# A change to a kernel

A Trainium2 kernel in Tile for eight cores. Each change is traced through the code before it is run; then its result is given, and at the end why.

## The inputs

From the reference program:

~~~python
kernel_name = 'mk_conv_preact_d2_conv_nchw512_6dc32e'
_drawn_inputs = setup_float32
def setup_float32(seed: int = 0):
    np.random.seed(seed)
    _w = jnp.asarray
    def _rec_inputs():
        import jax
        import jax.numpy as jnp
        _gk = jax.random.key(0)
        x = -9.26e-05 + 0.9999 * jax.random.normal(jax.random.fold_in(_gk, 1), (32, 512, 48, 48), jnp.float32)
        return x
    x = _rec_inputs()
    def _L0_conv_setup():
        import jax, jax.numpy as jnp
        import numpy as np
        K = 3
        M = 4
        key = jax.random.key(0)
        ks = jax.random.split(key, 10)
        N, C, H, W = (32, 512, 48, 48)
        Cm = C // M
        P = 512
        sc = 0.05
        x = jax.random.normal(ks[0], (N, C, H, W), jnp.float32)
        Wc = jax.random.normal(ks[1], (Cm, C), jnp.float32) * sc
        bc = jax.random.normal(ks[2], (Cm,), jnp.float32) * sc
        Wkk = jax.random.normal(ks[3], (K * K,), jnp.float32) * sc
        bkk = jax.random.normal(ks[4], (K * K,), jnp.float32) * sc
        Wck = jax.random.normal(ks[5], (Cm, 2), jnp.float32) * sc
        bck = jax.random.normal(ks[6], (Cm,), jnp.float32) * sc
        b_ad = jax.random.normal(ks[7], (Cm,), jnp.float32) * sc
        Wf = jax.random.normal(ks[8], (P, Cm), jnp.float32) * sc
        bf = jax.random.normal(ks[9], (P,), jnp.float32) * sc
        return {'x': x, 'Wc': Wc, 'bc': bc, 'Wkk': Wkk, 'bkk': bkk, 'Wck': Wck, 'bck': bck, 'b_ad': b_ad, 'Wf': Wf, 'bf': bf}
    _L0_conv_all = _L0_conv_setup()
    _L0_conv_in = {k: v for k, v in _L0_conv_all.items() if k in ('Wc', 'bc', 'Wkk', 'bkk', 'Wck', 'bck', 'b_ad', 'Wf', 'bf', )}
    del _L0_conv_all
    def _L1_conv_setup():
        import jax, jax.numpy as jnp
        import numpy as np
        key = jax.random.key(0)
        k1, k2 = jax.random.split(key)
        B, Cin, Cout, K, H, W = (32, 16, 16, 3, 256, 256)
        x = jax.random.normal(k1, (1, B * Cin, H, W), dtype=jnp.float32)
        kernels = jax.random.normal(k2, (B * Cout, Cin, K, K), dtype=jnp.float32)
        return {'x': x, 'kernels': kernels, 'batch_size': B}
    _L1_conv_all = _L1_conv_setup()
    _L1_conv_in = {k: v for k, v in _L1_conv_all.items() if k in ('kernels', )}
    del _L1_conv_all
    return {
        "x": x,
        "L0_conv_Wc": _L0_conv_in["Wc"],
        "L0_conv_bc": _L0_conv_in["bc"],
        "L0_conv_Wkk": _L0_conv_in["Wkk"],
        "L0_conv_bkk": _L0_conv_in["bkk"],
        "L0_conv_Wck": _L0_conv_in["Wck"],
        "L0_conv_bck": _L0_conv_in["bck"],
        "L0_conv_b_ad": _L0_conv_in["b_ad"],
        "L0_conv_Wf": _L0_conv_in["Wf"],
        "L0_conv_bf": _L0_conv_in["bf"],
        "L1_conv_kernels": _L1_conv_in["kernels"],
    }
def setup_float32(seed=0):
    import zlib
    import numpy as np
    out = dict(_drawn_inputs(seed))
    spreads = {}
    factors = {'L0_conv_bc': 8.0,
     'L0_conv_Wkk': 64.0,
     'L0_conv_bkk': 27.782,
     'L0_conv_b_ad': 44.279,
     'L0_conv_bf': 24.515}
    for name, (base, spread) in spreads.items():
        noise = np.random.default_rng([zlib.crc32(name.encode()), seed]).standard_normal(out[name].shape)
        drawn = base * np.exp(spread * noise) if base else spread * noise
        out[name] = jnp.asarray(drawn.astype(out[name].dtype))
    for name, factor in factors.items():
        out[name] = (out[name] * factor).astype(out[name].dtype)
    return out
def setup_inputs():
    return {k: jnp.asarray(v).astype(jnp.bfloat16) for k, v in setup_float32(0).items()}
~~~

## The kernel

This version passes the check below.

~~~python
import concourse.bass as bass
import concourse.tile as tile
from concourse import mybir
from concourse.libnrt import (
    PhysicalAddress,
    get_dma_mask_from_physical,
    logical_to_physical_core_id,
)
BF = mybir.dt.bfloat16
F32 = mybir.dt.float32
ALU = mybir.AluOpType
ACT = mybir.ActivationFunctionType
AX = mybir.AxisListType
ENG = mybir.EngineType
NS = 4
NB = 4
HW = 2304
CH = [(0, 10), (10, 10), (20, 10), (30, 10), (40, 8)]
TAPS = [(-1, -1), (-1, 0), (-1, 1), (0, -1), (0, 1), (1, -1), (1, 0), (1, 1), (0, 0)]
def pieces(s, b):
    if b > 1:
        return ((0, 3),)
    return ((0, 1), (1, 2), (2, 3))
def input_shard_spec():
    return {"x": (("core_a", "core_b", "hbm"), None, None, None)}
def _select(nc, t, pattern, conds, base_val):
    nc.gpsimd.memset(t, base_val)
    for base, mult, steps in conds:
        nc.gpsimd.affine_select(t, t, [[s, n] for s, n in zip(steps, pattern)], ALU.is_ge, 0.0, base=base,
                                channel_multiplier=mult)
def kernel(tc, ins, outs):
    nc = tc.nc
    out = outs[0]
    x = ins["x"]
    from contextlib import ExitStack
    with ExitStack() as es:
        wp = es.enter_context(tc.sbuf_pool(name="wts", bufs=1))
        xp = es.enter_context(tc.sbuf_pool(name="xp", bufs=1))
        sp = es.enter_context(tc.sbuf_pool(name="work", bufs=1))
        st = es.enter_context(tc.sbuf_pool(name="stat", bufs=2))
        rp = es.enter_context(tc.sbuf_pool(name="recv", bufs=1))
        su = es.enter_context(tc.sbuf_pool(name="setup", bufs=1))
        psA = psL = es.enter_context(tc.psum_pool(name="psA", bufs=6))
        psS = es.enter_context(tc.psum_pool(name="psS", bufs=2))
        slots = [[rp.tile([128, HW], BF, name=f"slot{c}_{i}") for i in range(2)] for c in range(1, 8)]
        _compute(tc, nc, ins, x, wp, xp, sp, st, su, psA, psL, psS, out, slots)
def _compute(tc, nc, ins, x, wp, xp, sp, st, su, psA, psL, psS, out, slots, exchange=True):
        X = [[xp.tile([128, HW], BF, name=f"X{s}_{b}") for b in range(NB)] for s in range(NS)]
        def load(s):
            for b in range(NB):
                nc.sync.dma_start(X[s][b][:], x[s, b * 128:(b + 1) * 128].rearrange("c h w -> c (h w)"))
        ones_f = wp.tile([128, 1], F32, name="ones_f")
        nc.vector.memset(ones_f[:], 1.0)
        warm = wp.tile([128, 1], F32, name="warm")
        nc.scalar.activation(warm[:], ones_f[:], ACT.Abs_reciprocal_sqrt)
        wc_sb = su.tile([128, 512], BF, name="wc_sb")
        for b in range(NB):
            for lo, hi in (((0, 768), (768, HW)) if b == 0 else ((0, HW),)):
                nc.sync.dma_start(X[0][b][:, lo:hi],
                                  x[0, b * 128:(b + 1) * 128].rearrange("c h w -> c (h w)")[:, lo:hi])
            if b == 1:
                nc.sync.dma_start(wc_sb[:], ins["L0_conv_Wc"][:, :])
        wf_sb = su.tile([128, 4, 128], BF, name="wf_sb")
        nc.sync.dma_start(wf_sb[:], ins["L0_conv_Wf"].rearrange("(b p) c -> p b c", p=128))
        C = su.tile([12, 9], BF, name="C")
        V = su.tile([12, 128], BF, name="V")
        R = wp.tile([12, 9, 128], BF, name="R")
        with tc.manual_schedule(engines={ENG.Pool}):
            identb = wp.tile([128, 128], BF, name="identb")
            G16 = wp.tile([128, 8, 16], F32, name="G16")
            _select(nc, identb[:], [128], [(0, 1, [-1]), (0, -1, [1])], 1.0)
            _select(nc, C[:], [9], [(-1, 1, [-1]), (1, -1, [1])], 1.0)
            nc.gpsimd.affine_select(C[:], C[:], [[0, 9]], ALU.is_ge, 1.0, base=10, channel_multiplier=-1)
            _select(nc, G16[:], [8, 16], [(0, 1, [-16, 0]), (15, -1, [16, 0])], 1.0 / 16.0)
        with nc.allow_non_contiguous_dma("the columns of Wck"):
            wck = ins["L0_conv_Wck"].rearrange("o j -> j o")
            for k in (0, 10):
                nc.sync.dma_start(V[k:k + 1, :], wck[0:1, :])
            nc.sync.dma_start(V[1:10, :], wck[1:2, :].broadcast_to([9, 128]))
        nc.sync.dma_start(V[11:12, :], ins["L0_conv_bck"][:].unsqueeze(0))
        nc.sync.dma_start(C[0:1, :], ins["L0_conv_Wkk"][:].unsqueeze(0))
        nc.sync.dma_start(C[10:11, :], ins["L0_conv_bkk"][:].unsqueeze(0))
        vr = wp.tile([6, 128], BF, name="vr")
        nc.sync.dma_start(vr[0:1, :], ins["L0_conv_bc"][:].unsqueeze(0))
        nc.sync.dma_start(vr[1:2, :], ins["L0_conv_b_ad"][:].unsqueeze(0))
        nc.sync.dma_start(vr[2:6, :], ins["L0_conv_bf"].rearrange("(b p) -> b p", p=128))
        k_sb = su.tile([128, 4, 144], BF, name="k_sb")
        nc.sync.dma_start(k_sb[:], ins["L1_conv_kernels"].rearrange("(b p) i k l -> p b (i k l)", p=128))
        for s in range(1, NS):
            load(s)
        eps = wp.tile([128, 1], F32, name="eps")
        nc.vector.memset(eps[:], 1e-5)
        ones_r = wp.tile([1, 16], BF, name="ones_r")
        nc.vector.memset(ones_r[:], 1.0)
        Gn = wp.tile([128, 128], F32, name="Gn")
        bd = wp.tile([128, 4, 16], BF, name="bd")
        bd2 = su.tile([128, 4, 16], BF, name="bd2")
        s64 = wp.tile([128, 64], BF, name="s64")
        hm = wp.tile([128, 2], F32, name="hm")
        with tc.manual_schedule(engines={ENG.Pool}):
            nc.gpsimd.tensor_scalar(bd2[:], G16[:, 4:8, :], 16.0, None, op0=ALU.mult)
            nc.gpsimd.tensor_scalar(bd[:], G16[:, 0:4, :], 16.0, None, op0=ALU.mult)
            nc.gpsimd.tensor_tensor(bd[:], bd[:], bd2[:], ALU.add)
            fpad = [wp.tile([128, 50, 50], BF, name=f"fpad{i}") for i in range(2)]
            nc.gpsimd.memset(fpad[0][:, 0:50:49, :], 0.0)
            nc.gpsimd.memset(fpad[0][:, 1:49, 0:50:49], 0.0)
            nc.gpsimd.tensor_tensor(s64[:], identb[:, 0:64], identb[:, 64:128], ALU.add)
            nc.gpsimd.tensor_scalar(Gn[:], G16[:].rearrange("p a b -> p (a b)"), 1.0 / 2304.0, None, op0=ALU.mult)
            _select(nc, hm[:], [2], [(0, 1, [-64]), (63, -1, [64])], 1.0)
            nc.gpsimd.tensor_tensor(R[:], C[:].unsqueeze(2).broadcast_to([12, 9, 128]),
                                    V[:].unsqueeze(1).broadcast_to([12, 9, 128]), ALU.mult)
            KE = su.tile([128, 4, 9, 4, 16], BF, name="KE")
            for b in range(NB):
                kv = k_sb[:, b, :].rearrange("p (i t) -> p t i", t=9)
                nc.gpsimd.tensor_copy(KE[:, b], kv.unsqueeze(2).broadcast_to([128, 9, 4, 16]))
            nc.gpsimd.memset(fpad[1][:, 0:50:49, :], 0.0)
            nc.gpsimd.memset(fpad[1][:, 1:49, 0:50:49], 0.0)
        gsT = [wp.tile([12, 128], BF, name=f"gsT{i}") for i in range(2)]
        for g in gsT:
            nc.vector.memset(g[:], 1.0)
        vf = wp.tile([128, 6], F32, name="vf")
        bc, bad, bf = vf[:, 0:1], vf[:, 1:2], vf[:, 2:6]
        WcT = wp.tile([128, 4, 128], BF, name="WcT")
        WfT = wp.tile([128, 4, 128], BF, name="WfT")
        L1W = wp.tile([128, 4, 9, 64], BF, name="L1W")
        ksum = su.tile([128, 4, 16], BF, name="ksum")
        kse = su.tile([128, 4, 4, 16], BF, name="kse")
        KS2 = wp.tile([128, 4, 2, 64], BF, name="KS2")
        def transposes(pool, tag, src):
            pt = pool.tile([128, 4, 128], BF, name="pt", tag=tag)
            for b in range(NB):
                nc.tensor.transpose(pt[:, b, :], src[:, b, :], identb[:])
            return pt
        def setup_v():
            pv = psS.tile([128, 6], BF, name="pv", tag="S")
            nc.tensor.transpose(pv[:], vr[:], identb[0:6, 0:6])
            nc.vector.tensor_copy(vf[:], pv[:])
        def keep_warm(n, pool=psA, tag="A"):
            pw = pool.tile([128, 512], F32, name="pw", tag=tag)
            for _ in range(n):
                nc.tensor.matmul(pw[:, 0:128], identb[:], identb[:], start=True, stop=True)
        bdv = bd[:].rearrange("p g i -> p (g i)")
        order = [(dy + 1) * 3 + dx + 1 for (dy, dx) in TAPS]
        pas = {}
        def setup_l1_mm(b):
            pa = psL.tile([128, 8, 64], F32, name="pa", tag="A")
            pc = psS.tile([128, 64], F32, name="pc", tag="S")
            kv = KE[:, b].rearrange("p t g i -> p t (g i)")
            for t in range(9):
                for a in range(2):
                    dst = pc[64 * a:64 * a + 64, :] if t == 8 else pa[64 * a:64 * a + 64, t, :]
                    nc.tensor.matmul(dst, kv[:, order[t], :], identb[:, 64 * a:64 * a + 64], start=True, stop=True,
                                     tile_position=(0, 64 * a))
            pas[b] = (pa, pc)
        def setup_l1_ev(b):
            pa, pc = pas[b]
            nc.vector.tensor_tensor(L1W[:, b, 8, :], pc[:], bdv, ALU.mult)
            nc.vector.tensor_tensor(L1W[:, b, 0:8, :], pa[:], bdv.unsqueeze(1).broadcast_to([128, 8, 64]), ALU.mult)
        def setup_ks_sum():
            with nc.allow_low_precision("the bias matmul takes bf16 tap sums"):
                nc.vector.reduce_sum(ksum[:].rearrange("p b i -> p (b i)"),
                                     k_sb[:].rearrange("p b (i t) -> p (b i) t", t=9), axis=AX.X)
            nc.gpsimd.tensor_copy(kse[:], ksum[:].unsqueeze(2).broadcast_to([128, 4, 4, 16]))
        def setup_ks():
            pk = psL.tile([128, 4, 64], F32, name="pk", tag="A")
            for b in range(NB):
                for a in range(2):
                    nc.tensor.matmul(pk[64 * a:64 * a + 64, b, :], kse[:, b].rearrange("p g i -> p (g i)"),
                                     identb[:, 64 * a:64 * a + 64], start=True, stop=True, tile_position=(0, 64 * a))
            pas["ks"] = pk
        def setup_ks_ev():
            pk = pas["ks"]
            for a in range(2):
                nc.vector.scalar_tensor_tensor(KS2[:, :, a, :], pk[:], hm[:, a:a + 1],
                                               bdv.unsqueeze(1).broadcast_to([128, 4, 64]), ALU.mult, ALU.mult)
        G16f = G16[:].rearrange("p a b -> p (a b)")
        class S:
            pass
        def first():
            c = S()
            c.sv = st.tile([128, 4, 12], F32, name="sv")
            nc.vector.memset(c.sv[:, 1:4, 2:3], 0.0)
            norm_tiles(c)
            ops = [[op for _, op in maxops(c, X[0][b], b)] for b in range(NB)]
            pms = []
            def square(b, k, lo, hi):
                jk = sp.tile([128, HW], BF, name="jk0", tag="xpad", bufs=4)
                nc.scalar.activation(jk[:, 0:hi - lo], X[0][b][:, lo:hi], ACT.Square, scale=1.0 / 48.0,
                                     accum_out=c.sv[:, b, 1 + k:2 + k])
            def sums(b):
                pm = psS.tile([128, 128], F32, name="pm0", tag="S")[:]
                for q in range(18):
                    nc.tensor.matmul(pm, identb[:], X[0][b][:, q * 128:(q + 1) * 128], start=q == 0, stop=q == 17)
                pms.append(pm)
            def f_mm(bs, chunks):
                for i in chunks:
                    r0, nr = CH[i]
                    for b in bs:
                        nc.tensor.matmul(c.pA[i][:], c.Wcs[:, b, :], X[0][b][:, r0 * 48:(r0 + nr) * 48],
                                         start=b == 0, stop=b == NB - 1)
            square(0, 0, 0, 768)
            square(0, 1, 768, HW)
            sums(0)
            ops[0][0]()
            ops[0][1]()
            square(1, 0, 0, HW)
            sums(1)
            ops[1][0]()
            mean(c, pms[0], 0)
            ops[0][2]()
            ops[0][3]()
            ops[1][1]()
            ops[0][4]()
            ops[1][2]()
            mean(c, pms[1], 1)
            ops[1][3]()
            ops[1][4]()
            pt = transposes(psA, "A", wc_sb[:].rearrange("p (b c) -> p b c", b=4))
            square(2, 0, 0, HW)
            norm_first(c, 0, 2)
            sums(2)
            ops[2][0]()
            norm_b(c, 0, 2, pt)
            mean(c, pms[2], 2)
            sums(3)
            mean(c, pms[3], 3)
            ops[2][1]()
            square(3, 0, 0, HW)
            c.pA = [psA.tile([128, CH[i][1], 48], F32, name="pA", tag="A") for i in range(4)]
            f_mm((0, 1), (0, 1))
            norm_first(c, 2, 3)
            f_mm((0, 1), (2, 3))
            ops[3][0]()
            pw = transposes(psS, "S", wf_sb[:])
            nc.scalar.copy(WfT[:], pw[:])
            norm_b(c, 2, 3, pt)
            norm_first(c, 3, 4)
            f_mm((2,), (0, 1, 2, 3))
            ops[2][2]()
            norm_b(c, 3, 4, pt)
            setup_v()
            ops[3][1]()
            ops[2][3]()
            ops[3][2]()
            ops[2][4]()
            ops[3][3]()
            ops[3][4]()
            norm_max(c)
            nc.scalar.copy(WcT[:], pt[:])
            f_mm((3,), (0, 1, 2, 3))
            fbias(0, c)
            fconv_ev(0, c, 0, c.pA[0])
            r0, nr = CH[1]
            nc.vector.tensor_scalar(fpad[0][:, 1 + r0:1 + r0 + nr, 1:49], c.pA[1][:], c.fb[:], 0.0, op0=ALU.add,
                                    op1=ALU.max)
            c.pA.append(psA.tile([128, CH[4][1], 48], F32, name="pA", tag="A"))
            f_mm((0, 1), (4,))
            keep_warm(5, psS, "S")
            pooled(0, c)
            f_mm((2, 3), (4,))
            dynw(0, c, 0)
            dynw(0, c, 1, nc.scalar)
            dynw(0, c, 2)
            keep_warm(6, psS, "S")
            for i in (2, 3, 4):
                fconv_ev(0, c, i, c.pA[i])
            return c
        def mean_mm(c, s, b, q0=0, q1=18):
            if b == 0 and q0 == 0:
                c.pm = psS.tile([128, 3, 128], F32, name="pm3", tag="S")
            for q in range(q0, q1):
                nc.tensor.matmul(c.pm[:, b, :], identb[:], X[s][b][:, q * 128:(q + 1) * 128], start=q == 0,
                                 stop=q == 17)
        def mean(c, pm, b):
            jk2 = sp.tile([128, 128], BF, name="jk2", tag="jk2")
            nc.vector.tensor_scalar(jk2[:], pm, 1.0 / 2304.0, 0.0, op0=ALU.mult, op1=ALU.add,
                                    accum_out=c.sv[:, b, 0:1])
        def maxops(c, xt, b):
            src = xt[:].rearrange("p (a r w) -> p a (r w)", a=3, r=16)
            mx = sp.tile([128, 3, 384], BF, name="mx", bufs=2)
            def first():
                nc.vector.tensor_tensor(mx[:], src[:, :, 0:384], src[:, :, 384:768], ALU.max)
            def half(n):
                return lambda: nc.vector.tensor_tensor(mx[:, :, 0:n], mx[:, :, 0:n], mx[:, :, n:2 * n], ALU.max)
            def last():
                nc.vector.tensor_reduce(c.sv[:, b, 3:12], mx[:, :, 0:48].rearrange("p a (c w) -> p a c w", c=3),
                                        axis=AX.X, op=ALU.max)
            return [(0.67, first), (0.4, half(192)), (0.3, half(96)), (0.2, half(48)), (0.25, last)]
        def stats_tasks(s):
            c = S()
            c.sv = st.tile([128, 4, 12], F32, name="sv")
            c.sx = st.tile([128, 1], F32, name="sx")
            dve, act = [], []
            for b in range(NB):
                xt = X[s][b]
                for k in range(2):
                    def square(xt=xt, b=b, k=k):
                        jk = sp.tile([128, 1152], BF, name="jk", tag="jk")
                        nc.scalar.activation(jk[:], xt[:, k * 1152:(k + 1) * 1152], ACT.Square, scale=1.0 / 48.0,
                                             accum_out=c.sv[:, b, 1 + k:2 + k])
                    act.append((1.1, square))
                if b == 3:
                    for acc, k in ((c.sv[:, 3, 0:1], 0), (c.sx[:], 1)):
                        def vtotal(xt=xt, acc=acc, k=k):
                            mx = sp.tile([128, 3, 384], BF, name="mx", bufs=2)
                            nc.vector.tensor_scalar(mx[:].rearrange("p a j -> p (a j)"),
                                                    xt[:, k * 1152:(k + 1) * 1152], 1.0 / 2304.0, 0.0, op0=ALU.mult,
                                                    op1=ALU.add, accum_out=acc)
                        if s == 1:
                            dve.append((1.3, vtotal))
                            continue
                        def total(xt=xt, acc=acc, k=k):
                            jk = sp.tile([128, 1152], BF, name="jk", tag="jk")
                            nc.scalar.activation(jk[:], xt[:, k * 1152:(k + 1) * 1152], ACT.Copy, scale=1.0 / 2304.0,
                                                 accum_out=acc)
                        act.append((1.1, total))
                box = []
                def start(xt=xt, b=b, box=box):
                    box.extend(op for _, op in maxops(c, xt, b))
                    box[0]()
                dve.append((0.67, start))
                for i, us in ((1, 0.4), (2, 0.3), (3, 0.2), (4, 0.25)):
                    dve.append((us, lambda i=i, box=box: box[i]()))
            return c, dve, act
        def norm_tiles(c):
            c.gm = st.tile([128, 4, 3], F32, name="gm")
            c.cv = st.tile([128, 4, 10], BF, name="cv")
            c.nv = st.tile([128, 4], F32, name="nv")
            c.rstd = st.tile([128, 4], F32, name="rstd")
            c.nmb = st.tile([128, 2, 4], BF, name="nmb")
            c.Wcs = st.tile([128, 4, 128], BF, name="Wcs")
        def norm_a(c, b0, b1):
            bs = slice(b0, b1)
            gm, nv = c.gm[:, bs], c.nv[:, bs]
            pg = psS.tile([128, b1 - b0, 3], F32, name="pg", tag="S")
            nc.tensor.matmul(pg[:], G16f, c.sv[:, bs, 0:3], start=True, stop=True)
            nc.vector.tensor_copy(gm, pg[:])
            nc.vector.tensor_tensor(nv, gm[:, :, 0], gm[:, :, 0], ALU.mult)
            nc.vector.tensor_tensor(gm[:, :, 1], gm[:, :, 1], gm[:, :, 2], ALU.add)
            nc.vector.tensor_tensor(c.cv[:, bs, 0], c.sv[:, bs, 0], gm[:, :, 0], ALU.subtract)
            nc.vector.tensor_tensor(nv, nv, gm[:, :, 1], ALU.subtract)
            nc.scalar.activation(c.rstd[:, bs], nv, ACT.Abs_reciprocal_sqrt, scale=-1.0, bias=eps[:])
            nc.vector.tensor_scalar(c.nmb[:, 0, bs], gm[:, :, 0], -1.0, None, op0=ALU.mult)
        def norm_first(c, b0, b1):
            pg = psS.tile([128, b1 - b0, 3], F32, name="pg", tag="S")
            nc.tensor.matmul(pg[:], G16f, c.sv[:, b0:b1, 0:3], start=True, stop=True)
            nc.vector.tensor_copy(c.gm[:, b0:b1], pg[:])
            be = st.tile([128, b1 - b0], F32, name="be")
            nc.vector.tensor_scalar(be[:], pg[:, :, 2], eps[:], None, op0=ALU.add)
            for b in range(b0, b1):
                gm, nv = c.gm[:, b], c.nv[:, b:b + 1]
                nc.vector.scalar_tensor_tensor(nv, gm[:, 0:1], gm[:, 0:1], gm[:, 1:2], ALU.mult, ALU.subtract)
                nc.scalar.activation(c.rstd[:, b:b + 1], nv, ACT.Abs_reciprocal_sqrt, scale=-1.0,
                                     bias=be[:, b - b0:b - b0 + 1])
            bs = slice(b0, b1)
            nc.vector.tensor_tensor(c.cv[:, bs, 0], c.sv[:, bs, 0], c.gm[:, bs, 0], ALU.subtract)
            nc.vector.tensor_scalar(c.nmb[:, 0, bs], c.gm[:, bs, 0], -1.0, None, op0=ALU.mult)
        def norm_b(c, b0, b1, W):
            for b in range(b0, b1):
                nc.vector.tensor_scalar(c.Wcs[:, b, :], W[:, b, :], c.rstd[:, b:b + 1], None, op0=ALU.mult)
            nc.vector.scalar_tensor_tensor(c.nmb[:, 1, b0:b1], c.gm[:, b0:b1, 0], -1.0, c.nmb[:, 0, b0:b1], ALU.mult,
                                           ALU.subtract)
        def norm_max(c):
            nc.vector.tensor_tensor(c.cv[:, :, 1:10], c.sv[:, :, 3:12], c.gm[:, :, 0:1].broadcast_to([128, 4, 9]),
                                    ALU.subtract)
        def norm(c):
            norm_tiles(c)
            norm_a(c, 0, NB)
            norm_max(c)
            norm_b(c, 0, NB, WcT)
        def fbias(s, c):
            pf = psS.tile([128, 1], F32, name="pf", tag="S")
            for b in range(NB):
                for k in range(2):
                    nc.tensor.matmul(pf[:], c.Wcs[:, b, :], c.nmb[:, k, b:b + 1], start=(b == 0 and k == 0),
                                     stop=(b == NB - 1 and k == 1))
            c.fb = st.tile([128, 1], F32, name="fb")
            nc.vector.tensor_tensor(c.fb[:], pf[:], bc, ALU.add)
        def pooled(s, c):
            gT = gsT[s % 2]
            pq = psS.tile([128, 132], F32, name="pq", tag="S")
            for b in range(NB):
                nc.tensor.matmul(pq[0:10, 0:128], c.cv[:, b, :], c.Wcs[:, b, :], start=b == 0, stop=False)
            nc.tensor.matmul(pq[0:10, 0:128], ones_r[0:1, 0:10], vr[0:1, :], start=False, stop=True)
            nc.scalar.activation(gT[0:10, :], pq[0:10, 0:128], ACT.Relu)
        def fconv_mm(s, c, ci):
            r0, nr = CH[ci]
            pA = psA.tile([128, nr, 48], F32, name="pA", tag="A")
            for b in range(NB):
                nc.tensor.matmul(pA[:], c.Wcs[:, b, :], X[s][b][:, r0 * 48:(r0 + nr) * 48], start=b == 0,
                                 stop=b == NB - 1)
            return pA
        def fconv_ev(s, c, ci, pA):
            r0, nr = CH[ci]
            nc.scalar.activation(fpad[s % 2][:, 1 + r0:1 + r0 + nr, 1:49], pA[:], ACT.Relu, bias=c.fb[:])
        def dynw(s, c, t, eng=None):
            if t == 0:
                c.dW = st.tile([128, 9, 128], BF, name="dW", tag="dW", bufs=1)
            pd = psL.tile([128, 3, 128], F32, name="pd", tag="A")
            nc.tensor.matmul(pd[:], gsT[s % 2][:], R[:, 3 * t:3 * t + 3, :], start=True, stop=True)
            if eng is nc.scalar:
                nc.scalar.activation(c.dW[:, 3 * t:3 * t + 3, :], pd[:], ACT.Relu)
            else:
                nc.vector.tensor_scalar(c.dW[:, 3 * t:3 * t + 3, :], pd[:], 0.0, None, op0=ALU.max)
        SQ = (((0, 20), (20, 10), (30, 10), (40, 8)), ((0, 20), (20, 20), (40, 8)), ((0, 20), (20, 28)),
              ((0, 20), (20, 28)))
        def f1(s, c, b, i):
            r0, nr = CH[i]
            pX = psL.tile([128, nr, 48], F32, name="pX", tag="A")
            nc.tensor.matmul(pX[:], WfT[:, b, :], c.y[:, r0:r0 + nr, :], start=True, stop=True)
            nc.vector.scalar_tensor_tensor(
                c.xpad[b][:, 1 + r0:1 + r0 + nr, 1:49], pX[:], bf[:, b:b + 1],
                X[s][b][:, r0 * 48:(r0 + nr) * 48].rearrange("p (r w) -> p r w", w=48),
                ALU.add, ALU.add, accum_out=c.s1[b][:, i:i + 1])
        def sq(s, c, b, j):
            r0, nr = SQ[b][j]
            jk = sp.tile([128, nr, 48], BF, name="jk3", tag="jk")
            nc.scalar.activation(jk[:], c.xpad[b][:, 1 + r0:1 + r0 + nr, 1:49], ACT.Square,
                                 accum_out=c.s1[b][:, 5 + j:6 + j])
        def dyn_mm(s, c, i, between):
            r0, nr = CH[i]
            fp = fpad[s % 2]
            pA = psA.tile([128, nr, 48], F32, name="pY", tag="A")
            for t in range(9):
                dy, dx = t // 3, t % 3
                nc.tensor.matmul(pA[:], c.dW[:, t, :], fp[:, r0 + dy:r0 + dy + nr, dx:dx + 48], start=t == 0,
                                 stop=t == 8)
                if t == 5:
                    between()
            nc.scalar.activation(c.y[:, r0:r0 + nr, :], pA[:], ACT.Identity, bias=bad)
        def norm1_a(s, c, b):
            s1 = c.s1[b]
            pg1 = psS.tile([128, 9], F32, name="pg1", tag="S")
            e = 5 + len(SQ[b])
            nc.tensor.matmul(pg1[:, 0:e], Gn[:], s1[:, 0:e], start=True, stop=True)
            m1 = st.tile([128, 2], F32, name="m1")
            nc.vector.reduce_sum(m1[:, 0:1], pg1[:, 0:5], axis=AX.X)
            nc.vector.reduce_sum(m1[:, 1:2], pg1[:, 5:e], axis=AX.X)
            nv1 = st.tile([128, 1], F32, name="nv1")
            nc.vector.scalar_tensor_tensor(nv1[:], m1[:, 0:1], m1[:, 0:1], m1[:, 1:2], ALU.mult, ALU.subtract)
            xpad = c.xpad[b]
            nc.scalar.activation(xpad[:, 0:50:49, :], m1[:, 0:1].unsqueeze(2).broadcast_to([128, 2, 50]), ACT.Copy)
            r1 = st.tile([128, 1], F32, name="r1")
            nc.scalar.activation(r1[:], nv1[:], ACT.Abs_reciprocal_sqrt, scale=-1.0, bias=eps[:])
            nc.scalar.activation(xpad[:, 1:49, 0:50:49], m1[:, 0:1].unsqueeze(2).broadcast_to([128, 48, 2]), ACT.Copy)
            c.n1[b] = (m1, r1)
        def norm1_b(s, c, b):
            m1, r1 = c.n1[b]
            KW = st.tile([128, 9, 64], BF, name="KW")
            nc.vector.tensor_scalar(KW[:, 0:8, :], L1W[:, b, 0:8, :], r1[:], None, op0=ALU.mult)
            nc.vector.scalar_tensor_tensor(KW[:, 8, :], L1W[:, b, 8, :], r1[:], s64[:], ALU.mult, ALU.add)
            nc.vector.scalar_tensor_tensor(m1[:, 0:1], m1[:, 0:1], -1.0, r1[:], ALU.mult, ALU.mult)
            mr = st.tile([128, 2], BF, name="mr")
            nc.vector.tensor_copy(mr[:, 0:1], m1[:, 0:1])
            nc.vector.tensor_tensor(mr[:, 1:2], m1[:, 0:1], mr[:, 0:1], ALU.subtract)
            c.kw[b] = (KW, mr)
        def conv1(s, c, b, hooks):
            xpad = c.xpad[b]
            KW, mr = c.kw[b]
            nb1 = st.tile([128, 2], F32, name="nb1")
            for k in range(3):
                pl = [psL.tile([128, 8, 48], F32, name=f"pl{a}", tag="A") for a in range(2)]
                for t, (dy, dx) in enumerate(TAPS):
                    for a in range(2):
                        for h in range(2):
                            r0 = (16 * k + 8 * h if len(pieces(s, b)) == 3 else 24 * h + 8 * k) + 1 + dy
                            nc.tensor.matmul(
                                pl[a][64 * h:64 * h + 64], KW[64 * a:64 * a + 64, t, :],
                                xpad[64 * a:64 * a + 64, r0:r0 + 8, 1 + dx:49 + dx],
                                start=t == 0, stop=t == 8, tile_position=(64 * a, 64 * h))
                if k == 0:
                    pbz = psS.tile([128, 2], F32, name="pbz", tag="S")
                    for a in range(2):
                        for h in range(2):
                            for j in range(2):
                                nc.tensor.matmul(pbz[64 * h:64 * h + 64, a:a + 1], KS2[:, b, a, :], mr[:, j:j + 1],
                                                 start=j == 0, stop=j == 1, tile_position=(0, 64 * h))
                    nc.vector.tensor_copy(nb1[:], pbz[:])
                for a in range(2):
                    p0, p1 = next(p for p in pieces(s, b) if p[0] <= k < p[1])
                    at = p0 * 768 + (a * (p1 - p0) + k - p0) * 384
                    o = X[s][b][:, at:at + 384].rearrange("p (r w) -> p r w", w=48)
                    if (a + k) % 2 == 0 and (b % 2 or k):
                        nc.vector.tensor_scalar(o, pl[a][:], nb1[:, a:a + 1], None, op0=ALU.add)
                    else:
                        nc.scalar.activation(o, pl[a][:], ACT.Identity, bias=nb1[:, a:a + 1])
                hooks[k]()
        class Background:
            def __init__(self):
                self.q = ([], [])
                self.owed = [0.0, 0.0]
            def fill(self, dve, act):
                self.q = (dve, act)
                self.owed = [0.0, 0.0]
            def __call__(self, *us):
                for i in range(2):
                    self.owed[i] += us[i]
                    while self.q[i] and self.owed[i] > 0:
                        t, op = self.q[i].pop(0)
                        self.owed[i] -= t
                        op()
        bg = Background()
        def f_chunk(s, c, i):
            p = fconv_mm(s, c, i)
            if i == 0:
                fbias(s, c)
            fconv_ev(s, c, i, p)
            if i == 1:
                pooled(s, c)
        with tc.manual_schedule(engines={ENG.PE, ENG.DVE, ENG.Activation, ENG.Pool}):
            c = first()
            setup_ks_sum()
            n, dve, act = stats_tasks(1)
            bg.fill(dve, act)
            for s in range(NS):
                c.y = sp.tile([128, 48, 48], BF, name="y", tag="y")
                c.xpad = [sp.tile([128, 50, 50], BF, name="xpad", tag="xpad", bufs=4) for b in range(NB)]
                c.s1 = [st.tile([128, 9], F32, name="s1", bufs=5) for b in range(NB)]
                c.n1, c.kw = {}, {}
                for i in range(5):
                    def behind(i=i):
                        if i >= 1:
                            for b in range(2):
                                f1(s, c, b, i - 1)
                        if s == 0 and i == 1:
                            setup_l1_mm(0)
                            setup_l1_ev(0)
                    dyn_mm(s, c, i, behind)
                    if i >= 2:
                        sq(s, c, 0, i - 2)
                    if i == 3:
                        sq(s, c, 1, 0)
                    if i < 4:
                        bg(0.8 if s else 1.0, (1.1, 1.1, 0.5 if s else 0, 0)[i])
                def fill(b, q0, q1):
                    if n:
                        mean_mm(n, s + 1, b, q0, q1)
                    else:
                        keep_warm(q1 - q0)
                fill(0, 0, 9)
                f1(s, c, 0, 4)
                sq(s, c, 0, 3)
                f1(s, c, 1, 4)
                f1(s, c, 2, 0)
                fill(0, 9, 18)
                fill(1, 0, 8)
                norm1_a(s, c, 0)
                sq(s, c, 1, 1)
                sq(s, c, 1, 2)
                if s == 0:
                    setup_l1_mm(1)
                    setup_ks()
                    fill(1, 8, 14)
                else:
                    fill(1, 8, 18)
                    if n:
                        fill(2, 0, 12)
                norm1_b(s, c, 0)
                f1(s, c, 2, 1)
                if s == 0:
                    setup_ks_ev()
                    setup_l1_ev(1)
                def h00():
                    f1(s, c, 2, 2)
                    f1(s, c, 2, 3)
                    norm1_a(s, c, 1)
                    sq(s, c, 2, 0)
                    if n and s:
                        mean_mm(n, s + 1, 2, 12, 18)
                def h01():
                    norm1_b(s, c, 1)
                    f1(s, c, 2, 4)
                    sq(s, c, 2, 1)
                    if s == 0:
                        bg(0.7, 1.1)
                def h02():
                    if s == 0:
                        setup_l1_mm(2)
                        setup_l1_ev(2)
                        bg(0.2, 0)
                    else:
                        f1(s, c, 3, 0)
                        f1(s, c, 3, 1)
                        if n:
                            for b in range(3):
                                mean(n, n.pm[:, b, :], b)
                    bg(0.6, 1.1)
                def h10():
                    if s == 0:
                        f1(s, c, 3, 0)
                        f1(s, c, 3, 1)
                        norm1_a(s, c, 2)
                        bg(0.6, 1.1)
                    else:
                        f1(s, c, 3, 2)
                        norm1_a(s, c, 2)
                        f1(s, c, 3, 3)
                        sq(s, c, 3, 0)
                        bg(0.6, 0)
                def h11():
                    norm1_b(s, c, 2)
                    if s == 0:
                        bg(0.7, 1.1)
                    else:
                        f1(s, c, 3, 4)
                        sq(s, c, 3, 1)
                        bg(0.4, 0)
                def h12():
                    if s == 0:
                        for i in range(2, 5):
                            f1(s, c, 3, i)
                        sq(s, c, 3, 0)
                        setup_l1_mm(3)
                        sq(s, c, 3, 1)
                        setup_l1_ev(3)
                        mean_mm(n, s + 1, 1, 14, 18)
                        bg(0.8, 0)
                    else:
                        bg(0.8, 1.1)
                def h20():
                    if s == 0:
                        mean_mm(n, s + 1, 2)
                        norm1_a(s, c, 3)
                        for b in range(3):
                            mean(n, n.pm[:, b, :], b)
                        bg(0.5, 0.6)
                    else:
                        norm1_a(s, c, 3)
                        bg(0.9, 1.1)
                def h21():
                    norm1_b(s, c, 3)
                    bg(0.9, 1.1)
                def h22():
                    bg(99, 99)
                    if n:
                        nc.vector.tensor_tensor(n.sv[:, 3, 0:1], n.sv[:, 3, 0:1], n.sx[:], ALU.add)
                def h30():
                    if n:
                        norm(n)
                        bg(0.7, 1.1)
                def h31():
                    if n:
                        f_chunk(s + 1, n, 0)
                        bg(0.4, 1.1)
                def h32():
                    if n:
                        f_chunk(s + 1, n, 1)
                        bg(0.4, 0.6)
                        f_chunk(s + 1, n, 2)
                        dynw(s + 1, n, 0)
                        bg(0.4, 0.6)
                        f_chunk(s + 1, n, 3)
                        dynw(s + 1, n, 1)
                        bg(0.4, 0.5)
                        f_chunk(s + 1, n, 4)
                        dynw(s + 1, n, 2)
                conv1(s, c, 0, (h00, h01, h02))
                conv1(s, c, 1, (h10, h11, h12))
                conv1(s, c, 2, (h20, h21, h22))
                if s + 2 < NS:
                    nn, dve, act = stats_tasks(s + 2)
                    bg.fill(dve, act)
                else:
                    nn = None
                    bg.fill([], [])
                conv1(s, c, 3, (h30, h31, h32))
                c, n = n, nn
        if not exchange:
            return
        def piece(t, p):
            return t[:, p[0] * 768:p[1] * 768]
        def store_slot(n, b, t, p):
            dst = out[n, b * 128:(b + 1) * 128].rearrange("c r w -> c (r w)")
            for lo, hi in (((0, 1152), (1152, 2304)) if p == (0, 3) else ((p[0] * 768, p[1] * 768),)):
                nc.sync.dma_start(dst[:, lo:hi], t[:, lo:hi])
        def store(n, b, t, p):
            dst = out[n, b * 128:(b + 1) * 128].rearrange("(a c) r w -> c a (r w)", a=2)
            for h in range(2):
                lo, m = (h * 1152, 1152) if p == (0, 3) else (p[0] * 768 + h * 384, 384)
                nc.sync.dma_start(dst[:, :, lo:lo + m],
                                  piece(t[64 * h:64 * h + 64], p).rearrange("p (a j) -> p a j", a=2))
        allslots = [t[:] for pair in slots for t in pair]
        with tc.collective(replica_groups=[list(range(8))], sems=44, shared_outs=allslots) as cc:
            credit = cc.sems[0:2]
            def arr(r, b, j):
                return cc.sems[2 + (r - 1) * 6 + (b % 2) * 3 + j]
            for arm in tc.SwitchCoreId([ENG.Pool, ENG.SP], n=512):
                rank = arm.logical % 8
                base = arm.logical - rank
                def addr(r):
                    phys = logical_to_physical_core_id(base + r, arm.node_id_4)
                    return PhysicalAddress.from_phys(phys, node_id=arm.node_id_4)
                me = addr(rank)
                if rank == 0:
                  with tc.manual_schedule(engines={ENG.Pool, ENG.SP}):
                    for i in range(NS * NB):
                        s, b = divmod(i, NB)
                        for j, p in enumerate(pieces(s, b)):
                            store(s, b, X[s][b], p)
                            for c in range(1, 8):
                                pa = addr(c)
                                slot = slots[c - 1][i % 2]
                                inc = bin(get_dma_mask_from_physical(pa.phys, me.phys)).count("1")
                                cc.wait_inc(arr(c, b, j), 4 * inc, acquire=[piece(slot[:], p)])
                                store_slot(c * NS + s, b, slot[:], p)
                                if i + 2 < NS * NB and j == len(pieces(s, b)) - 1:
                                    cc.remote_sem_update(credit[i % 2], pid=pa.pnc, routing_id=pa.rid,
                                                         dma_engine_mask=get_dma_mask_from_physical(me.phys, pa.phys),
                                                         release=[slot[:]])
                else:
                    z = addr(0)
                    mask = get_dma_mask_from_physical(me.phys, z.phys)
                    back = bin(get_dma_mask_from_physical(z.phys, me.phys)).count("1")
                    for i in range(NS * NB):
                        s, b = divmod(i, NB)
                        if i >= 2:
                            cc.wait_inc(credit[i % 2], back, block_collective=True)
                        for j, p in enumerate(pieces(s, b)):
                            n = (p[1] - p[0]) * 384
                            for a in range(2):
                                for h in range(2):
                                    to = slots[rank - 1][i % 2][64 * a:64 * a + 64, p[0] * 768 + h * n:][:, 0:n]
                                    at = X[s][b][64 * h:64 * h + 64, p[0] * 768 + a * n:][:, 0:n]
                                    cc.remote_dma(to, at, remote_sem=arr(rank, b, j), pid=z.pnc, routing_id=z.rid,
                                                  dma_engine_mask=mask)
~~~

## The check

Each version is built for the chip and then run in the instruction-level simulator with its race detector on. The run must end, and the outputs must be finite and agree with the reference within bounds. A version can fail by a data race, a semaphore race, a deadlock, NaN or inf, wrong values, a read of memory that it has not written, or a refusal by the build. The simulator fills memory that was never written with NaN and refuses most reads of bytes that still belong to an earlier tile. Tile gives a tile its slot at its first write; tiles of one tag take their slots in the order in which the code first writes them, while other ready work may be reordered; a deadlock over slots is found when the kernel is built.

## Change 1, to the kernel above

~~~diff
--- before.py
+++ after.py
@@ -231,14 +231,13 @@
             norm_first(c, 2, 3)
             f_mm((0, 1), (2, 3))
             ops[3][0]()
+            norm_b(c, 2, 3, pt)
+            norm_first(c, 3, 4)
             pw = transposes(psS, "S", wf_sb[:])
             nc.scalar.copy(WfT[:], pw[:])
-            norm_b(c, 2, 3, pt)
-            norm_first(c, 3, 4)
             f_mm((2,), (0, 1, 2, 3))
             ops[2][2]()
             norm_b(c, 3, 4, pt)
-            setup_v()
             ops[3][1]()
             ops[2][3]()
             ops[3][2]()
@@ -248,6 +247,7 @@
             norm_max(c)
             nc.scalar.copy(WcT[:], pt[:])
             f_mm((3,), (0, 1, 2, 3))
+            setup_v()
             fbias(0, c)
             fconv_ev(0, c, 0, c.pA[0])
             r0, nr = CH[1]
@@ -261,7 +261,7 @@
             dynw(0, c, 0)
             dynw(0, c, 1, nc.scalar)
             dynw(0, c, 2)
-            keep_warm(6, psS, "S")
+            keep_warm(3, psS, "S")
             for i in (2, 3, 4):
                 fconv_ev(0, c, i, c.pA[i])
             return c
@@ -401,7 +401,8 @@
             if eng is nc.scalar:
                 nc.scalar.activation(c.dW[:, 3 * t:3 * t + 3, :], pd[:], ACT.Relu)
             else:
-                nc.vector.tensor_scalar(c.dW[:, 3 * t:3 * t + 3, :], pd[:], 0.0, None, op0=ALU.max)
+                for lo, hi in (((0, 1), (1, 3)) if s == 0 and t == 0 else ((0, 3),)):
+                    nc.vector.tensor_scalar(c.dW[:, 3 * t + lo:3 * t + hi, :], pd[:, lo:hi, :], 0.0, None, op0=ALU.max)
         SQ = (((0, 20), (20, 10), (30, 10), (40, 8)), ((0, 20), (20, 20), (40, 8)), ((0, 20), (20, 28)),
               ((0, 20), (20, 28)))
         def f1(s, c, b, i):
@@ -520,7 +521,7 @@
                 for i in range(5):
                     def behind(i=i):
                         if i >= 1:
-                            for b in range(2):
+                            for b in range(2 if s else 1):
                                 f1(s, c, b, i - 1)
                         if s == 0 and i == 1:
                             setup_l1_mm(0)
@@ -528,7 +529,7 @@
                     dyn_mm(s, c, i, behind)
                     if i >= 2:
                         sq(s, c, 0, i - 2)
-                    if i == 3:
+                    if i == 3 and s:
                         sq(s, c, 1, 0)
                     if i < 4:
                         bg(0.8 if s else 1.0, (1.1, 1.1, 0.5 if s else 0, 0)[i])
@@ -537,60 +538,88 @@
                         mean_mm(n, s + 1, b, q0, q1)
                     else:
                         keep_warm(q1 - q0)
-                fill(0, 0, 9)
+                if s == 0:
+                    f1(s, c, 1, 0)
+                    fill(0, 0, 6)
+                else:
+                    fill(0, 0, 9)
                 f1(s, c, 0, 4)
                 sq(s, c, 0, 3)
-                f1(s, c, 1, 4)
-                f1(s, c, 2, 0)
-                fill(0, 9, 18)
-                fill(1, 0, 8)
+                if s == 0:
+                    f1(s, c, 1, 1)
+                    f1(s, c, 1, 2)
+                    fill(0, 6, 18)
+                else:
+                    f1(s, c, 1, 4)
+                    f1(s, c, 2, 0)
+                    fill(0, 9, 18)
+                    fill(1, 0, 8)
                 norm1_a(s, c, 0)
-                sq(s, c, 1, 1)
-                sq(s, c, 1, 2)
+                if s == 0:
+                    sq(s, c, 1, 0)
+                else:
+                    sq(s, c, 1, 1)
+                    sq(s, c, 1, 2)
                 if s == 0:
                     setup_l1_mm(1)
                     setup_ks()
-                    fill(1, 8, 14)
+                    fill(1, 0, 14)
                 else:
                     fill(1, 8, 18)
                     if n:
                         fill(2, 0, 12)
                 norm1_b(s, c, 0)
-                f1(s, c, 2, 1)
                 if s == 0:
+                    setup_l1_ev(1)
+                    f1(s, c, 1, 3)
+                    f1(s, c, 1, 4)
                     setup_ks_ev()
-                    setup_l1_ev(1)
+                    sq(s, c, 1, 1)
+                    sq(s, c, 1, 2)
+                else:
+                    f1(s, c, 2, 1)
                 def h00():
+                    if s == 0:
+                        f1(s, c, 2, 0)
+                        f1(s, c, 2, 1)
+                        return
                     f1(s, c, 2, 2)
                     f1(s, c, 2, 3)
                     norm1_a(s, c, 1)
                     sq(s, c, 2, 0)
-                    if n and s:
+                    if n:
                         mean_mm(n, s + 1, 2, 12, 18)
                 def h01():
+                    if s == 0:
+                        norm1_a(s, c, 1)
+                        f1(s, c, 2, 2)
+                        sq(s, c, 2, 0)
+                        setup_l1_mm(2)
+                        return
                     norm1_b(s, c, 1)
                     f1(s, c, 2, 4)
                     sq(s, c, 2, 1)
-                    if s == 0:
-                        bg(0.7, 1.1)
                 def h02():
                     if s == 0:
-                        setup_l1_mm(2)
+                        norm1_b(s, c, 1)
+                        f1(s, c, 2, 3)
+                        f1(s, c, 2, 4)
                         setup_l1_ev(2)
-                        bg(0.2, 0)
+                        sq(s, c, 2, 1)
+                        bg(0.6, 1.1)
                     else:
                         f1(s, c, 3, 0)
                         f1(s, c, 3, 1)
                         if n:
                             for b in range(3):
                                 mean(n, n.pm[:, b, :], b)
-                    bg(0.6, 1.1)
+                        bg(0.6, 1.1)
                 def h10():
                     if s == 0:
                         f1(s, c, 3, 0)
                         f1(s, c, 3, 1)
                         norm1_a(s, c, 2)
-                        bg(0.6, 1.1)
+                        bg(0.9, 1.1)
                     else:
                         f1(s, c, 3, 2)
                         norm1_a(s, c, 2)
~~~

### Trace

1. The hunks in order.
   - `first()`: `norm_b(c, 2, 3, pt)` and `norm_first(c, 3, 4)` move above the `wf_sb` transposes (PSUM tag S). `setup_v()` (pv, tag S, writes vf) moves to just before `fbias`.
   - `keep_warm(6)` becomes 3 (tag S).
   - `dynw`: for s=0, t=0 the DVE evacuation of `pd` splits into [0:1] and [1:3].
   - `behind`: for s=0 only b=0 gets f1 in the loop. `sq(s, c, 1, 0)` there now needs s>0.
   - After the loop at s=0, f1(1,0..4) are spread out; the fills become (0,0,6), (0,6,18), (1,0,14) on `pm3`; sq(1,0..2) move; `setup_l1_ev(1)` precedes `setup_ks_ev`.
   - h00, h01, h02: the s=0 branches hold f1(2,·), norm1_a(1), setup_l1_mm(2), norm1_b(1), setup_l1_ev(2).
   - h10: bg amount 0.6 becomes 0.9.

2. `norm_first(c, 3, 4)` earlier. Are its inputs ready? It reads `c.sv[:, 3:4, 0:3]`. Column 0 comes from `mean(c, pms[3], 3)`, column 1 from `square(3, 0, 0, HW)`, and column 2 from the memset of `c.sv[:, 1:4, 2:3]`. All three precede it in the code. Tag S has two slots: pg(2,3) and pg(3,4) hold them, then `pw` needs pg(2,3) back. Its readers are the gm copy and `be`, both earlier on DVE. ACT runs rstd[2], rstd[3], then the WfT copy, and none of these needs `pw` first. `norm_b(c, 2, 3, pt)` needs only rstd[2] and gm[2]. No cycle arises.

3. `setup_v()` later. Who reads vf before it? `bc` is read in `fbias`, `bad` in `dyn_mm`, `bf` in `f1`. `norm_max`, `norm_b` and `pooled` do not touch vf; `pooled` uses `vr[0:1, :]`. `setup_v()` sits directly above `fbias(0, c)`, so the write is first. Slot for pv: it needs pg(3,4) or pw free. Their readers are DVE ops already passed and the `nc.scalar.copy(WfT[:], pw[:])`, which ACT meets before WcT. Then pf needs the remaining slot, already released. ACT's next op after WcT, `fconv_ev(0, c, 0, ...)`, waits for `c.fb`, which depends on DVE's vf copy, which depends on PE's pv. PE's pv comes after `f_mm((3,), ...)`, whose Wcs[3] comes from an earlier `norm_b(c, 3, 4, pt)`. The chain ends.

4. Tag A in `first()`: pt plus pA[0..3] are five, and pA[4] is the sixth. `dynw`'s pd reuses pt (last read by the WcT copy) or pA[0], pA[1]. This is untouched by the moves. `keep_warm(3)` only drops matmuls whose tile nobody reads.

5. `dynw` split: `pd` is [128, 3, 128]; slices 0:1 and 1:3 write dW 0:1 and 1:3, together all of 0:3. Shapes match, with one PSUM input and an SBUF bf16 output on DVE. dW is complete before `dyn_mm` reads tap 2.

6. f1 coverage at s=0.
   - b=0: chunks 0..3 in `behind` for i=1..4, chunk 4 after the loop.
   - b=1: chunk 0, then 1 and 2, then 3 and 4, all before `conv1(s, c, 0, ...)`.
   - b=2: 0, 1 in h00; 2 in h01; 3, 4 in h02.
   - b=3: 0, 1 in h10; 2..4 in h12.

   Each chunk occurs exactly once. All of y is written by ACT within the five `dyn_mm` calls.

7. Does any sq read unwritten xpad? sq(0,0..2) at i=2,3,4 reads rows up to 20, 30, 40, with chunks up to 1, 2, 3 done. sq(1,0) (rows 0–20) follows f1(1,0), (1,1). sq(1,1) and sq(1,2) follow f1(1,3), (1,4). sq(2,0) in h01 needs chunks 0 and 1 from h00. sq(2,1), rows 20–48, follows f1(2,3), (2,4) in h02. Columns of s1 are then complete: e=8 for b=1 before norm1_a(1) in h01, and e=7 for b=2 before norm1_a(2) in h10.

8. `pm3` fills. (0,0,6) has b==0 and q0==0, so it creates the tile; (0,6,18) stops at 17; (1,0,14) and then `mean_mm(n, s + 1, 1, 14, 18)` in h12 make 18. b=2 runs whole in h20. Do start flags collide in that bank? The Trainium skill's PSUM page says a first matmul clears the written-bits of the whole bank on the 32-partition quadrants it writes (here all four). Intervening matmuls target other tiles, hence other banks.

9. Tag S with pm3 holding one slot until h20, so one slot is left. PE order of the others, with the DVE op that frees each: pg1(0) by the reduces in norm1_a(0); pc(1) by `setup_l1_ev(1)`; pbz of conv1(0) by the nb1 copy; pg1(1) by its reduces in h01; pc(2) by `setup_l1_ev(2)` in h02; pbz of conv1(1); pg1(2); pc(3). Could DVE wait on a later PE instruction before freeing pc(1)? Between mm(1) and ev(1) DVE has only norm1_b(0), fed by r1 and L1W[0]. Before ev(2) DVE has the pl evacuation of k=2, norm1_b(1), f1(2,3), f1(2,4). Their PE work uses tag A and precedes pbz of conv1(1). There is no circular wait.

10. Tag A around h01 and h02: PE writes pl of k=1 (two), pX(2,2), pa(2), pl of k=2 (two), then pX(2,3) and pX(2,4). The last two need pl of k=1 back. Those are evacuated by ACT (a=0) and DVE (a=1) before h01's own ops. Earlier, pa(1) and pk stand while pX(1,3), pX(1,4) are written: four at most beside drained ones. pk is freed by `setup_ks_ev`, before conv1(0)'s evacuations; even if pl is written first, two more fit in six.

11. Operands for the weights: KS2 is written by `setup_ks_ev` before conv1(0) reads it in pbz. L1W[1] is written before norm1_b(1) in h02, L1W[2] in h02 before norm1_b(2) in h11. `c.kw[1]` exists before conv1(1). KW has two slots: KW(1) is written while conv1(0) uses KW(0), and KW(2) arrives during conv1(1), after conv1(0)'s matmuls. m1 and r1 of b=1 are consumed in h02, before norm1_a(2).

12. Are xpad[1] borders written before conv1(1)? norm1_a(1)'s two ACT copies in h01 read m1 before norm1_b(1) rewrites it, which Tile orders. f1's interior and these borders are disjoint.

13. Residual reads: f1(2,·) reads X[0][2] in conv1(0)'s hooks; conv1(0) writes only X[0][0]. Background tasks read X[1] and are drained by `bg(99, 99)` in h22, so changed owed amounts only shift them. For s≥1 each else branch repeats the earlier sequence, and `if n:` in h00 there equals the former `if n and s:`.

14. Nothing found fails. The riskiest new access is the pc(2) tile written in h01 while pm3 holds the other S slot; `setup_l1_ev(2)` in h02, placed before conv1(1)'s pbz, closes it. The forecast is that the version passes.

Verdict before the run: it passes the check (chance of passing: 93 in 100).

### Result

The version passed the check.

## Why change 1 passed

A near version deadlocked:

~~~text
concourse.bass_interp.DeadlockException: Deadlock detected!
Tile pbz_770 (needed by I-771, InstMatmult from kernel.py::477) is waiting for a slot of tag 'S' of pool 'psS' (bufs=2); all of that tag's slots are held by pc_670, pm3_626.
If the tiles on a line above must be live at the same time, raise bufs= for their tag or give some of them another tag.
Core 0, ins I-772, InstMatmult from kernel.py::477 deadlocked waiting for instruction I-771, InstMatmult from kernel.py::477 to start in instruction I-772
Core 0, ins I-773, InstMatmult from kernel.py::477 deadlocked waiting for instruction I-772, InstMatmult from kernel.py::477 to start in instruction I-773
[cut]
~~~

From that version to this one:

~~~diff
--- before.py
+++ after.py
@@ -571,4 +571,5 @@
                 norm1_b(s, c, 0)
                 if s == 0:
+                    setup_l1_ev(1)
                     f1(s, c, 1, 3)
                     f1(s, c, 1, 4)
@@ -581,7 +582,5 @@
                     if s == 0:
                         f1(s, c, 2, 0)
-                        setup_l1_ev(1)
                         f1(s, c, 2, 1)
-                        norm1_a(s, c, 1)
                         return
                     f1(s, c, 2, 2)
@@ -592,18 +591,21 @@
                         mean_mm(n, s + 1, 2, 12, 18)
                 def h01():
+                    if s == 0:
+                        norm1_a(s, c, 1)
+                        f1(s, c, 2, 2)
+                        sq(s, c, 2, 0)
+                        setup_l1_mm(2)
+                        return
                     norm1_b(s, c, 1)
-                    if s == 0:
-                        f1(s, c, 2, 2)
-                        f1(s, c, 2, 3)
-                        sq(s, c, 2, 0)
                     f1(s, c, 2, 4)
                     sq(s, c, 2, 1)
-                    if s == 0:
-                        bg(0.4, 1.1)
                 def h02():
                     if s == 0:
-                        setup_l1_mm(2)
+                        norm1_b(s, c, 1)
+                        f1(s, c, 2, 3)
+                        f1(s, c, 2, 4)
                         setup_l1_ev(2)
-                        bg(0.2, 0)
+                        sq(s, c, 2, 1)
+                        bg(0.6, 1.1)
                     else:
                         f1(s, c, 3, 0)
@@ -612,5 +614,5 @@
                             for b in range(3):
                                 mean(n, n.pm[:, b, :], b)
-                    bg(0.6, 1.1)
+                        bg(0.6, 1.1)
                 def h10():
                     if s == 0:
@@ -618,5 +620,5 @@
                         f1(s, c, 3, 1)
                         norm1_a(s, c, 2)
-                        bg(0.6, 1.1)
+                        bg(0.9, 1.1)
                     else:
                         f1(s, c, 3, 2)
~~~

The tight place is tag S, with bufs=2. From `fill(0, 0, 6)` the tile `pm3` holds one slot until the `mean` calls in `h20`. Every other S tile of that stretch therefore passes through the single remaining slot, and each must be drained by an instruction that does not itself wait for the next S tile.

`setup_l1_mm(1)` writes `pc` into that slot, and only `setup_l1_ev(1)` reads it. The next S tile is `pbz`, written by `conv1(s, c, 0, ...)` at `if k == 0`, before `hooks[k]()` runs `h00`. This version calls `setup_l1_ev(1)` right after `norm1_b(s, c, 0)`, ahead of `conv1`, so `pc` is free when `pbz` needs a slot.

The near version called it inside `h00`. On DVE the read of `pc` then stood behind `nc.vector.tensor_copy(nb1[:], pbz[:])`, which needs `pbz`, which needs the slot of `pc`. The message says this: `pbz_770` waits while the slots are held by `pc_670, pm3_626`.

The rule is in the message (a tile waits while its tag's slots are held) and in the code (manual DVE order). The earlier kernel also called `setup_l1_ev(1)` before `conv1`. The deadlock was found when the near version was built, so that version reached no chip.

The trace in hindsight. Step 9 decided it: it put `pc(1)` ahead of `pbz` of conv1(0), freed by `setup_l1_ev(1)`, with `pm3` in the other slot. That is the very pair in the near version's message. Step 2 has two false clauses. It says that none of rstd[2], rstd[3] and the WfT copy needs `pw` first, but `nc.scalar.copy(WfT[:], pw[:])` reads `pw`; only the two rstd ops do without it, and they stand ahead, so no cycle follows. It also says that `norm_b(c, 2, 3, pt)` needs only rstd[2] and gm[2], but `norm_b` reads `pt` and `c.nmb[:, 0]` too; both are written earlier in the code. Step 9's list is incomplete: it leaves out `pbz` of conv1(2), which comes after `pc(3)` is drained by `setup_l1_ev(3)` in `h12`, and pg1(3), which comes in `h20` ahead of the `mean` calls and after the nb1 copy drains that `pbz`; both close too. Step 14 put the greatest risk on `pc(2)`, whose drain in `h02` also precedes the next `pbz`; the near run broke at `pc(1)`. The pass settles the tag A count of step 10 and the moved `setup_v()` of step 3. No step rested on left-out lines.

To carry over. When evacuations are moved across a hook boundary in a manually ordered kernel, list the tiles of each small tag in write order, subtract any long-lived one, and, where a single slot remains, check that each drain stands on its engine's queue before any instruction that needs the next tile of that tag.
